# A change to a kernel

A Trainium2 kernel in Tile. Each change is traced through the code before it is run; then its result is given, and at the end why.

## The inputs

From the reference program:

~~~python
kernel_name = 'mk_xattn_ffn_d2_seqx_r4_9ff374'
~~~

The reference program's inputs, by name, type and shape:

~~~text
x: float32 [2, 512, 1024]
ctx_4096: float32 [2, 1024, 1024]
mask_BxSxS2_ff0: float32 [2, 512, 1024]
L0_xattn_x1_scale: float32 [1]
L0_xattn_x1_zp: float32 [1]
L0_xattn_x2_scale: float32 [1]
L0_xattn_x2_zp: float32 [1]
L0_ffn_W: float32 [1024, 1024]
L0_ffn_b: float32 [1024]
L0_ffn_A: float32 [8, 16, 1024]
L0_ffn_B: float32 [8, 1024, 16]
L0_ffn_router_W: float32 [8, 1024]
L0_ffn_router_b: float32 [8]
L1_xattn_wq: float32 [1024, 4096]
L1_xattn_wk: float32 [1024, 1024]
L1_xattn_wv: float32 [1024, 1024]
L1_xattn_wo: float32 [4096, 1024]
L1_ffn_W_up: float32 [1024, 1024]
L1_ffn_gate_w: float32 [4, 1024]
L1_ffn_expert_bias: float32 [4]
L1_ffn_lora_A: float32 [4, 8, 1024]
L1_ffn_lora_B: float32 [4, 1024, 8]
~~~

## The kernel

This version passes the check below.

~~~python
from contextlib import ExitStack
from itertools import chain
import numpy as np
import concourse.bass as bass
import concourse.tile as tile
from concourse import mybir
from concourse._compat import with_exitstack
from concourse.bass import ts
from concourse.masks import make_identity
F32 = mybir.dt.float32
BF16 = mybir.dt.bfloat16
AF = mybir.ActivationFunctionType
ALU = mybir.AluOpType
AX = mybir.AxisListType
P = 128
B, S, D = 2, 512, 1024
S2 = 1024
NH, NKV, DH = 32, 8, 128
GRP = NH // NKV
E0, R0 = 8, 16
E1, R1 = 4, 8
Q_START, Q_END = 179, S - 1
LORA_SCALING = 2.0
EPS = 1e-5
QMAX = 255.0
RND = 12582912.0
QMID = 128.0
NT = S // P
NC = D // P
NKT = S2 // P
HALF = 512
ATT_SCALE = float(np.float32(1.0) / np.sqrt(np.float32(DH)))
@with_exitstack
def decoder_kernel(
    ctx: ExitStack,
    tc: tile.TileContext,
    x_in: bass.AP,
    ctx_in: bass.AP,
    ctxT_in: bass.AP,
    maskT_in: bass.AP,
    qparams: dict,
    w0T: bass.AP,
    b0: bass.AP,
    a0T: bass.AP,
    bl0T: bass.AP,
    r0T: bass.AP,
    rb0: bass.AP,
    wq: bass.AP,
    wk: bass.AP,
    wv: bass.AP,
    wo: bass.AP,
    wupT: bass.AP,
    gaT: bass.AP,
    ebias: bass.AP,
    bl1T: bass.AP,
    cos_in: bass.AP,
    sin_in: bass.AP,
    out: bass.AP,
):
    nc = tc.nc
    const = ctx.enter_context(tc.tile_pool(name="const", bufs=1))
    sb = ctx.enter_context(tc.tile_pool(name="sb", bufs=1))
    ps = ctx.enter_context(tc.tile_pool(name="ps", bufs=2, space=bass.MemoryType.PSUM))
    dr = ctx.enter_context(tc.tile_pool(name="dr", bufs=1, space=bass.MemoryType.DRAM))
    n_tiles = [0]
    def new(shape, tag, bufs, dtype=F32):
        n_tiles[0] += 1
        return sb.tile(list(shape), dtype, tag=tag, name=f"{tag}_{n_tiles[0]}", bufs=bufs)
    def u8(shape, dtype=F32):
        return new(shape, "u8", 14, dtype)
    def u4(shape, dtype=F32):
        return new(shape, "u4", 17, dtype)
    def u2(shape, dtype=F32):
        return new(shape, "u2", 10, dtype)
    def small(shape):
        return new(shape, "small", 16)
    def ps_wide():
        n_tiles[0] += 1
        return ps.tile([P, D], F32, tag="wide", name=f"wide_{n_tiles[0]}", bufs=2)
    def ps_b(shape=(P, HALF), dtype=F32):
        n_tiles[0] += 1
        return ps.tile(list(shape), dtype, tag="b", name=f"b_{n_tiles[0]}", bufs=4)
    def ps_tr():
        return ps_b((P, 4, P))
    def spill(shape, name):
        return dr.tile(list(shape), F32, tag=name, name=name, bufs=1)
    ident = const.tile([P, P], F32, name="ident")
    make_identity(nc, ident)
    eps_t = const.tile([P, 1], F32, name="eps_t")
    nc.gpsimd.memset(eps_t, EPS)
    prefer = const.tile([P, E1], F32, name="prefer")
    for e in range(E1):
        nc.gpsimd.memset(prefer[:, e : e + 1], float(E1 - e))
    sel = const.tile([P, E0], F32, name="sel")
    nc.vector.tensor_reduce(sel, ident.rearrange("p (e r) -> p e r", r=R0), AX.X, ALU.add)
    qp = {}
    for name, ap in qparams.items():
        t = const.tile([P, 1], F32, name=f"qp_{name}")
        nc.gpsimd.dma_start(t, ap.partition_broadcast(P))
        qp[name] = t
    for side in ("x1", "x2"):
        t = const.tile([P, 1], F32, name=f"qp_inv_{side}")
        nc.vector.reciprocal(t, qp[f"{side}_scale"])
        qp[f"{side}_inv"] = t
    c_x1 = const.tile([P, 1], F32, name="c_x1")
    c_x2 = const.tile([P, 1], F32, name="c_x2")
    for c_t, side in ((c_x1, "x1"), (c_x2, "x2")):
        nc.vector.tensor_scalar(c_t, qp[f"{side}_zp"], -1.0, QMID, ALU.mult, ALU.add)
    kc2 = const.tile([P, 1], F32, name="kc2")
    nc.vector.tensor_scalar_mul(kc2, c_x2, float(D))
    s12 = const.tile([P, 1], F32, name="s12")
    nc.vector.tensor_tensor(s12, qp["x1_scale"], qp["x2_scale"], ALU.mult)
    ident_b = const.tile([P, P], BF16, name="ident_b")
    nc.vector.tensor_copy(ident_b, ident)
    ones_b = const.tile([P, P], BF16, name="ones_b")
    nc.vector.memset(ones_b, 1.0)
    rb_t = const.tile([P, E0], F32, name="rb_t")
    nc.gpsimd.dma_start(rb_t, rb0.partition_broadcast(P))
    eb_t = const.tile([P, E1], F32, name="eb_t")
    nc.gpsimd.dma_start(eb_t, ebias.partition_broadcast(P))
    r0_t = const.tile([P, NC, E0], F32, name="r0_t")
    nc.gpsimd.dma_start(r0_t, r0T.rearrange("(c p) e -> p c e", p=P))
    NGA = E1 + E1 * R1
    ga_t = const.tile([P, NC, NGA], F32, name="ga_t")
    nc.gpsimd.dma_start(ga_t, gaT.rearrange("(c p) e -> p c e", p=P))
    cos_t = [const.tile([P, HALF], F32, name="cos_t"), None]
    sin_t = [const.tile([P, HALF], F32, name="sin_t"), None]
    evac = [0]
    def copy_out(dst, src):
        evac[0] += 1
        if evac[0] % 2:
            nc.scalar.copy(dst, src)
        else:
            nc.vector.tensor_copy(dst, src)
    def layernorm(x_t):
        stats = small([P, 2, 6])
        for i in range(2):
            nc.vector.bn_stats(stats[:, i, :], x_t[:, ts(i, HALF)])
        mv = small([P, 2])
        nc.vector.bn_aggr(mv, stats)
        rstd = small([P, 1])
        nc.scalar.activation(rstd, mv[:, 1:2], AF.Sqrt, bias=eps_t)
        nc.vector.reciprocal(rstd, rstd)
        h = u4([P, D])
        nc.vector.tensor_scalar(h, x_t, mv[:, 0:1], rstd, ALU.subtract, ALU.mult)
        return h
    def quantized(dst, src, side):
        nc.vector.tensor_scalar(
            src, src, qp[f"{side}_inv"], qp[f"{side}_zp"], ALU.mult, ALU.add
        )
        nc.vector.tensor_scalar(src, src, 0.0, QMAX, ALU.max, ALU.min)
        nc.vector.tensor_scalar(dst, src, RND, RND + QMID, ALU.add, ALU.subtract)
    def transposed(src, dsts):
        tr = ps_wide().rearrange("p (i n) -> p i n", n=P)
        for i in range(NC):
            nc.tensor.transpose(tr[:, i, :], src[:, ts(i, P)], ident)
        nc.scalar.copy(dsts[0], tr[:, 0:4, :])
        nc.vector.tensor_copy(dsts[1], tr[:, 4:8, :])
    def rope(dst, acc, half, scale):
        rot = u2([P, HALF])
        nc.scalar.activation(rot[0:64, :], acc[64:128, :], AF.Copy, scale=scale)
        nc.scalar.activation(rot[64:128, :], acc[0:64, :], AF.Copy, scale=scale)
        nc.vector.scalar_tensor_tensor(
            dst, acc, scale, cos_t[half], ALU.mult, ALU.mult
        )
        nc.vector.tensor_tensor(rot, rot, sin_t[half], ALU.mult)
        nc.vector.tensor_tensor(dst, dst, rot, ALU.add)
    def left_sums(eng, a11, a12, a21, a22, fresh):
        s3, s2, s4 = fresh(), fresh(), fresh()
        eng.tensor_tensor(s3, a11, a21, ALU.subtract)
        eng.tensor_tensor(a21, a21, a22, ALU.add)
        eng.tensor_tensor(s2, a21, a11, ALU.subtract)
        eng.tensor_tensor(s4, a12, s2, ALU.subtract)
        return [a11, a12, s4, a22, a21, s2, s3]
    def right_sums(eng, b11, b12, b21, b22, fresh):
        t3, t2, t4 = fresh(), fresh(), fresh()
        eng.tensor_tensor(t3, b22, b12, ALU.subtract)
        eng.tensor_tensor(b12, b12, b11, ALU.subtract)
        eng.tensor_tensor(t2, b22, b12, ALU.subtract)
        eng.tensor_tensor(t4, b21, t2, ALU.subtract)
        return [b11, b21, b22, t4, b12, t2, t3]
    def seven(product, emit):
        banks = {}
        for i in (1, 2, 6, 7, 5, 4, 3):
            first = {2: 1, 4: 7, 3: 5}.get(i, i)
            if i == first:
                banks[i] = ps_b()
            acc = banks[first]
            product(i, acc, i == first)
            if i == 1:
                u, c22, c21 = u2([P, HALF]), None, None
                nc.scalar.copy(u, acc)
            elif i == 2:
                emit(0, 0, acc)
            elif i == 6:
                nc.vector.tensor_tensor(u, u, acc, ALU.add)
            elif i == 7:
                c22 = u2([P, HALF])
                nc.vector.tensor_tensor(c22, u, acc, ALU.add)
            elif i == 5:
                nc.vector.tensor_tensor(c22, c22, acc, ALU.add)
                emit(1, 1, c22)
            elif i == 4:
                c21 = u2([P, HALF])
                nc.vector.tensor_tensor(c21, u, acc, ALU.add)
                emit(1, 0, c21)
            else:
                nc.vector.tensor_tensor(u, u, acc, ALU.add)
                emit(0, 1, u)
            yield
    def seven_onto(product, place, order=(1, 6, 2, 7, 5, 4, 3)):
        banks = {}
        for i in order:
            first = {2: 1, 4: 7, 3: 5}.get(i, i)
            if i == first:
                banks[i] = ps_b()
            acc = banks[first]
            product(i, acc, i == first)
            if i == 1:
                u = u2([P, HALF])
                nc.scalar.copy(u, acc)
            elif i == 6:
                nc.vector.tensor_tensor(u, u, acc, ALU.add)
            else:
                c = place(*{2: (0, 0), 7: (1, 1), 5: (1, 1), 4: (1, 0), 3: (0, 1)}[i])
                nc.vector.tensor_tensor(c, c, acc, ALU.add)
                if i != 2 and i != 7:
                    nc.gpsimd.tensor_tensor(c, c, u, ALU.add)
            yield
    def pair(a, b):
        for _ in range(2):
            next(a)
            yield
            next(b)
            yield
        yield from a
        yield from b
    def weave(main, side, every, skip=0):
        for i, _ in enumerate(main):
            if i >= skip and (i - skip) % every == 0:
                next(side, None)
    def advance(stretches, n):
        for _ in range(n):
            next(stretches)
    def accumulate(acc, pairs, start):
        for k, (lhsT, rhs) in enumerate(pairs):
            nc.tensor.matmul(
                acc,
                lhsT,
                rhs,
                start=start and k == 0,
                stop=k == len(pairs) - 1,
                skip_group_check=True,
            )
    def quad_weights(dram, q):
        raw = []
        for mh in range(2):
            for ch in range(2):
                w = u4([P, 4, 256])
                nc.sync.dma_start(w, dram[q, mh, ch])
                raw.append(w)
        return quad_sums(raw)
    def quad_sums(raw):
        return left_sums(nc.vector, *raw, lambda: u4([P, 4, 256]))
    x = [None] * B
    def rows(b, t):
        return x[b][t // 2][:, t % 2, :]
    def halves():
        return [u8([P, 2, D]) for _ in range(2)]
    kT_d = [[spill([P, S2], f"kT{b}_{g}") for g in range(NKV)] for b in range(B)]
    v_d = [[spill([P, NKT, 256], f"v{b}_{g}") for g in range(NKV // 2)] for b in range(B)]
    x_d = [[spill([P, 2, D], f"x{b}_{i}") for i in range(2)] for b in range(B)]
    q_d = [[spill([P, S], f"q{b}_{hd}") for hd in range(NH)] for b in range(B)]
    wo_d = [{i: spill([P, 2, HALF], f"wo{g}_{i}") for i in (4, 5, 6, 7)} for g in range(NKV)]
    def context_quarter(b, ch, kh, queue):
        t = u8([P, 4, HALF])
        queue.dma_start(
            t,
            ctxT_in[b, ts(ch, 4 * P), ts(kh, HALF)].rearrange("(c p) n -> p c n", p=P),
        )
        return t
    def context_sums(quarters):
        return right_sums(nc.vector, *quarters, lambda: u8([P, 4, HALF]))
    def quantized_product(b):
        x[b] = halves()
        for t in range(NT):
            nc.sync.dma_start(rows(b, t), x_in[b, ts(t, P), :])
        q2 = [u8([P, 4, D], BF16) for _ in range(2)]
        for k in range(NKT):
            c_t = u4([P, D])
            nc.sync.dma_start(c_t, ctx_in[b, ts(k, P), :])
            quantized(q2[k // 4][:, k % 4, :], c_t, "x2")
            if k % 2:
                yield
        x1T = u8([P, NC, S], BF16)
        rsum, l1s = [], []
        def turned(t):
            tr = ps_wide().bitcast(BF16)[:, 0 : NC * P].rearrange("p (c n) -> p c n", c=NC)
            for c in range(NC):
                nc.tensor.transpose(tr[:, c, :], l1s[t][:, ts(c, P)], ident_b)
            copy_out(x1T[:, :, ts(t, P)], tr)
        for t in range(NT):
            h = layernorm(rows(b, t))
            l1 = u2([P, D], BF16)
            quantized(l1, h, "x1")
            r = small([P, 1])
            nc.scalar.activation(h, l1, AF.Copy, accum_out=r)
            nc.vector.tensor_scalar(r, r, c_x2, None, ALU.mult)
            rsum.append(r)
            l1s.append(l1)
            if t:
                turned(t - 1)
            yield
        turned(NT - 1)
        cs = ps_wide()
        for n in range(2):
            for k in range(NKT):
                nc.tensor.matmul(
                    cs[:, ts(n, HALF)],
                    ones_b,
                    q2[k // 4][:, k % 4, ts(n, HALF)],
                    start=(k == 0),
                    stop=(k == NKT - 1),
                )
        csum = u4([P, D])
        nc.vector.tensor_scalar(csum, cs, kc2, c_x1, ALU.add, ALU.mult)
        yield
        for t in range(NT):
            acc = ps_wide()
            for n in range(2):
                for c in range(NC):
                    nc.tensor.matmul(
                        acc[:, ts(n, HALF)],
                        x1T[:, c, ts(t, P)],
                        q2[c // 4][:, c % 4, ts(n, HALF)],
                        start=(c == 0),
                        stop=(c == NC - 1),
                    )
            y = u4([P, D])
            nc.vector.scalar_tensor_tensor(y, acc, rsum[t], csum, ALU.add, ALU.add)
            xs = rows(b, t)
            nc.vector.scalar_tensor_tensor(xs, y, s12, xs, ALU.mult, ALU.add)
            yield
    def keys(b, q, ctx_ops, w):
        def group(m):
            def product(i, acc, start):
                accumulate(
                    acc,
                    [(w[i - 1][:, c, ts(m, P)], ctx_ops[i - 1][:, c, :]) for c in range(4)],
                    start,
                )
            def emit(i, j, src):
                dst = u2([P, HALF]) if (i, j) == (0, 0) else src
                rope(dst, src, j, 1.0)
                nc.sync.dma_start(kT_d[b][4 * q + 2 * i + m][:, ts(j, HALF)], dst)
            return seven(product, emit)
        return pair(group(0), group(1))
    def values(b, q, ctx_ops, w):
        def blocks(kp):
            def product(i, acc, start):
                for n in range(2):
                    accumulate(
                        acc[:, ts(n, 256)],
                        [
                            (ctx_ops[i - 1][:, c, ts(2 * kp + n, P)], w[i - 1][:, c, :])
                            for c in range(4)
                        ],
                        start and n == 0,
                    )
            def emit(i, j, src):
                if (i, j) == (0, 0):
                    dst = u2([P, HALF])
                    nc.scalar.copy(dst, src)
                    src = dst
                nc.sync.dma_start(
                    v_d[b][2 * q + i][:, 4 * j + 2 * kp : 4 * j + 2 * kp + 2, :],
                    src.rearrange("p (k n) -> p k n", k=2),
                )
            return seven(product, emit)
        return pair(blocks(0), blocks(1))
    def transposed_norm(b, places):
        h = None
        for t in range(NT + 1):
            ahead = layernorm(rows(b, t)) if t < NT else None
            if t:
                transposed(h, [places[j][t - 1] for j in range(2)])
            h = ahead
            yield
    def normed(b, tile, n):
        if n == 2:
            hs = [tile([P, 4, S]) for _ in range(2)]
            quarters = [[hs[ch][:, :, ts(th, 256)] for ch in range(2)] for th in range(2)]
        else:
            quarters = [[tile([P, 4, 256]) for _ in range(2)] for _ in range(2)]
        steps = transposed_norm(
            b,
            [[quarters[t // 2][j][:, :, ts(t % 2, P)] for t in range(NT)] for j in range(2)],
        )
        return quarters, steps
    def token_sums(quarters, fresh):
        return left_sums(
            nc.vector, quarters[0][0], quarters[0][1], quarters[1][0], quarters[1][1], fresh
        )
    def chunk(quarters, c, t):
        return quarters[t // 2][c // 4][:, c % 4, ts(t % 2, P)]
    def matrix(dram, tile, n):
        parts = []
        for i in range(4 // n):
            quarters = []
            for ch in range(2):
                for nh in range(2):
                    t = tile([P, n, HALF])
                    nc.sync.dma_start(
                        t,
                        dram[4 * P * ch + n * P * i : 4 * P * ch + n * P * (i + 1), ts(nh, HALF)].rearrange(
                            "(c p) n -> p c n", p=P
                        ),
                    )
                    quarters.append(t)
            parts.append(right_sums(nc.vector, *quarters, lambda: tile([P, n, HALF])))
        return lambda i, c: parts[c // n][i - 1][:, c % n, :]
    def linear(b, h_ops, w_ops, tT, bl):
        def blocks(s):
            lora = {2: (0, 0), 4: (1, 0), 5: (1, 1), 3: (2, 1)}
            def product(i, acc, start):
                pairs = [
                    (h_ops[i - 1][:, c, ts(s, P)], w_ops(i, c))
                    for c in range(4)
                ]
                if i in lora:
                    th, nh = lora[i]
                    pairs.append((tT()[th][:, ts(s, P)], bl[:, ts(nh, HALF)]))
                accumulate(acc, pairs, start)
            return seven_onto(
                product,
                lambda i, j: rows(b, 2 * i + s)[:, ts(j, HALF)],
                (1, 2, 6, 7, 5, 4, 3),
            )
        return pair(blocks(0), blocks(1))
    def split_tokens(tT, diff):
        nc.vector.tensor_tensor(diff, tT[:, 0:256], tT[:, 256:S], ALU.subtract)
        return tT[:, 0:256], tT[:, 256:S], diff
    def routed(b, quarters, a_t, b_t, result):
        for t in range(NT):
            nc.gpsimd.tensor_tensor(rows(b, t), rows(b, t), b_t, ALU.add)
        qm = small([P, 2, NC])
        for j in range(2):
            cs = slice(4 * j, 4 * j + 4)
            nc.vector.tensor_reduce(
                qm[:, 0, cs], quarters[0][j][:, :, Q_START:], AX.X, ALU.add
            )
            nc.vector.tensor_reduce(
                qm[:, 1, cs], quarters[1][j][:, :, : Q_END - 256], AX.X, ALU.add
            )
        nc.vector.tensor_tensor(qm[:, 0, :], qm[:, 0, :], qm[:, 1, :], ALU.add)
        nc.vector.tensor_scalar_mul(qm[:, 0, :], qm[:, 0, :], 1.0 / (Q_END - Q_START))
        yield
        yield
        racc = ps_b()
        for c in range(NC):
            nc.tensor.matmul(
                racc[:, :E0],
                qm[:, 0, c : c + 1].to_broadcast([P, P]),
                r0_t[:, c, :],
                start=(c == 0),
                stop=(c == NC - 1),
            )
        lg = small([P, E0])
        nc.vector.tensor_tensor(lg, racc[:, :E0], rb_t, ALU.add)
        nmx = small([P, 1])
        nc.vector.tensor_reduce(nmx, lg, AX.X, ALU.max, negate=True)
        ssum = small([P, 1])
        nc.scalar.activation(lg, lg, AF.Exp, bias=nmx, accum_out=ssum)
        nc.vector.reciprocal(ssum, ssum)
        nc.vector.tensor_tensor(lg, lg, sel, ALU.mult)
        rt = small([P, 1])
        nc.vector.tensor_reduce(rt, lg, AX.X, ALU.add)
        nc.vector.tensor_scalar(rt, rt, ssum, LORA_SCALING, ALU.mult, ALU.mult)
        yield
        yield
        yield
        tacc = ps_b()
        for th in range(2):
            for c in range(NC):
                nc.tensor.matmul(
                    tacc[:, ts(th, 256)],
                    a_t[:, c, :],
                    quarters[th][c // 4][:, c % 4, :],
                    start=(c == 0),
                    stop=(c == NC - 1),
                )
        tT, diff = u2([P, S]), u2([P, 256])
        nc.vector.tensor_scalar(tT, tacc, rt, None, ALU.mult)
        result[b] = split_tokens(tT, diff)
        yield
    def queries(q, h_ops, w):
        def head(m):
            def product(i, acc, start):
                accumulate(
                    acc,
                    [(w[i - 1][:, c, ts(m, P)], h_ops[i - 1][:, c, :]) for c in range(4)],
                    start,
                )
            def emit(i, j, src):
                dst = u2([P, HALF]) if (i, j) == (0, 0) else src
                rope(dst, src, 0, ATT_SCALE)
                nc.sync.dma_start(q_d[j][4 * q + 2 * i + m], dst)
            return seven(product, emit)
        return head(0), head(1)
    def output_sums(g):
        raw = []
        for kh in range(2):
            t = u8([P, 2, 2, HALF])
            nc.sync.dma_start(
                t,
                wo[ts(2 * g + kh, 2 * P), :].rearrange("(i p) (j n) -> p j i n", p=P, j=2),
            )
            raw.append(t)
        sums = u8([P, 2, 2, HALF])
        places = iter([sums[:, 0], sums[:, 1], raw[1][:, 0]])
        ops = right_sums(
            nc.vector, raw[0][:, 0], raw[0][:, 1], raw[1][:, 0], raw[1][:, 1], lambda: next(places)
        )
        for i in (4, 5, 6, 7):
            nc.sync.dma_start(wo_d[g][i], ops[i - 1])
    def output_operand(g, i):
        t = u4([P, 2, HALF])
        if i < 4:
            kh, nh = {1: (0, 0), 2: (1, 0), 3: (1, 1)}[i]
            nc.sync.dma_start(
                t,
                wo[ts(2 * g + kh, 2 * P), ts(nh, HALF)].rearrange("(i p) n -> p i n", p=P),
            )
        else:
            nc.sync.dma_start(t, wo_d[g][i])
        return t
    def over_partitions(src, op, negate=False):
        src = src.rearrange("p (q t) -> p t q", t=NT)
        tr = ps_wide()[:, 0:HALF].rearrange("p (t q) -> p t q", t=NT)
        for t in range(NT):
            nc.tensor.transpose(tr[:, t, :], src[:, t, :], ident)
        r = small([P, NT])
        nc.vector.tensor_reduce(r, tr, AX.X, op, negate=negate)
        return r
    def to_row(col):
        n_tiles[0] += 1
        row = dr.tile([S], F32, tag="row", name=f"row_{n_tiles[0]}", bufs=8)
        nc.scalar.dma_start(row.rearrange("(p t) -> p t", t=NT), col)
        return row
    def from_row(row):
        t = u2([P, S])
        nc.scalar.dma_start(t, row.partition_broadcast(P))
        return t
    mask = [None] * 4
    class Head:
        def __init__(self, n, kv, oT):
            self.b, self.hd = n // NH, n % NH
            self.kT, self.v = kv
            self.oT = oT
            self.qT = u2([P, S])
            nc.sync.dma_start(self.qT, q_d[self.b][self.hd])
            self.e = []
        def scores(self, j):
            if j % 2 == 0:
                self.e.append(u8([P, 4, S]))
            sc = ps_wide()
            for n in range(2):
                nc.tensor.matmul(
                    sc[:, ts(n, HALF)],
                    self.kT[:, ts(2 * j + n, P)],
                    self.qT,
                    start=True,
                    stop=True,
                )
            if self.hd == 0:
                mask[j] = u4([P, 2, S])
                nc.sync.dma_start(
                    mask[j],
                    maskT_in[self.b, ts(j, 2 * P), :].rearrange("(k p) q -> p k q", p=P),
                )
            js = slice(2 * (j % 2), 2 * (j % 2) + 2)
            nc.vector.tensor_tensor(
                self.e[j // 2][:, js, :], sc.rearrange("p (k q) -> p k q", k=2), mask[j], ALU.add
            )
        def tree(self):
            e = self.e
            m = self.m = u4([P, 2, S])
            nc.vector.tensor_tensor(m, e[0][:, 0:2, :], e[0][:, 2:4, :], ALU.max)
            yield
            nc.vector.tensor_tensor(m, m, e[1][:, 0:2, :], ALU.max)
            yield
            nc.vector.tensor_tensor(m, m, e[1][:, 2:4, :], ALU.max)
            yield
            nc.vector.tensor_tensor(m[:, 0, :], m[:, 0, :], m[:, 1, :], ALU.max)
            yield
        def turn_maximum(self):
            self.nmx = over_partitions(self.m[:, 0, :], ALU.max, True)
            self.nmx = to_row(self.nmx)
        def turn_sum(self):
            den = over_partitions(self.d[:, 0, :], ALU.add)
            nc.vector.reciprocal(den, den)
            self.den = to_row(den)
        def place_maximum(self):
            self.nmf = ps_b()
            nc.scalar.copy(self.nmf, self.nmx)
        def exponential(self, j):
            e = self.e[j]
            nc.vector.tensor_tensor(
                e, e, self.nmf.unsqueeze(1).to_broadcast([P, 4, S]), ALU.add
            )
            nc.scalar.activation(e, e, AF.Exp)
            if j == 0:
                d = self.d = u4([P, 2, S])
                nc.gpsimd.tensor_tensor(d, e[:, 0:2, :], e[:, 2:4, :], ALU.add)
            else:
                d = self.d
                nc.gpsimd.tensor_tensor(d, d, e[:, 0:2, :], ALU.add)
                nc.gpsimd.tensor_tensor(d, d, e[:, 2:4, :], ALU.add)
                nc.gpsimd.tensor_tensor(d[:, 0, :], d[:, 0, :], d[:, 1, :], ALU.add)
        def attend(self, j):
            if j == 0:
                self.acc = ps_b()
            for k in range(4 * j, 4 * j + 4):
                nc.tensor.matmul(
                    self.acc,
                    self.v[:, k, :],
                    self.e[j][:, k % 4, :],
                    start=(k == 0),
                    stop=(k == NKT - 1),
                )
            if j:
                nc.scalar.copy(self.oT, self.acc)
        def normalize(self):
            nc.gpsimd.tensor_tensor(self.oT, self.oT, self.den, ALU.mult)
    def projection(b, o_ops, w_ops):
        for s in range(2):
            def product(i, acc, start):
                accumulate(
                    acc,
                    [(o_ops[i - 1][:, h, ts(s, P)], w_ops[i][:, h, :]) for h in range(2)],
                    start,
                )
            yield from seven_onto(product, lambda i, j: rows(b, 2 * i + s)[:, ts(j, HALF)])
    def attention(extra):
        total = B * NH
        heads, outs, kv = {}, {}, {}
        stretches = iter(())
        def begin(n):
            if n >= total:
                return
            gg = n // GRP
            if gg not in kv:
                b, g = gg // NKV, gg % NKV
                kT = u4([P, S2])
                nc.sync.dma_start(kT, kT_d[b][g])
                v = u4([P, NKT, DH])
                nc.sync.dma_start(v, v_d[b][g // 2][:, :, ts(g % 2, DH)])
                kv[gg] = kT, v
                outs[gg] = u8([P, GRP, S])
            heads[n] = Head(n, kv[gg], outs[gg][:, n % GRP, :])
        begin(0)
        for n in range(-2, total + GRP + 1):
            new, mid, old = heads.get(n + 2), heads.get(n + 1), heads.get(n)
            begin(n + 3)
            if new:
                for j in range(4):
                    new.scores(j)
            yield
            if n - 1 in heads:
                heads.pop(n - 1).normalize()
            if n == 2:
                w_ops = {i: output_operand(0, i) for i in (1, 6, 2, 7, 5, 4, 3)}
            if n == GRP - 1 or n == NH:
                x[n // NH] = halves()
                for t, d in zip(x[n // NH], x_d[n // NH]):
                    nc.sync.dma_start(t, d)
            if GRP <= n <= total and n % GRP == 0:
                oT = outs.pop(n // GRP - 1)
                sums = u8([P, 3, 2, 256])
                places = iter(range(3))
                o_ops = left_sums(
                    nc.gpsimd,
                    oT[:, 0:2, 0:256],
                    oT[:, 2:4, 0:256],
                    oT[:, 0:2, 256:S],
                    oT[:, 2:4, 256:S],
                    lambda: sums[:, next(places)],
                )
                following = n // GRP - 1, o_ops
            tree = new.tree() if new else iter(())
            k = (n - 1) % GRP
            if n > GRP and k == 0:
                gg, o_ops = following
                stretches = projection(gg // NKV, o_ops, dict(w_ops))
            for _ in range(3 + k % 2):
                next(tree, None)
                next(stretches, None)
            if n > GRP and gg + 1 < B * NKV:
                for i in {2: (1, 6, 2), 3: (7, 5, 4, 3)}.get(k, ()):
                    w_ops[i] = output_operand((gg + 1) % NKV, i)
            for _ in range(extra.pop(n, 0)):
                next(tree, None)
                next(extra["products"])
            for _ in tree:
                pass
            yield
            if old:
                old.turn_sum()
                old.attend(0)
            if mid:
                mid.place_maximum()
                mid.exponential(0)
            if old:
                old.den = from_row(old.den)
            if new:
                new.turn_maximum()
            if mid:
                mid.exponential(1)
            if new:
                new.nmx = from_row(new.nmx)
            if old:
                old.attend(1)
            yield
    def gated(quarters):
        zT, diff = u2([P, S]), u2([P, 256])
        gaccs = []
        for t in range(NT):
            if t % 2 == 0:
                gacc2 = ps_b((P, 2, 256))
            gacc = gacc2[:, t % 2]
            for c in range(NC):
                nc.tensor.matmul(
                    gacc[:, :NGA],
                    chunk(quarters, c, t),
                    ga_t[:, c, :],
                    start=(c == 0),
                    stop=(c == NC - 1),
                )
            gaccs.append(gacc)
        zs = []
        for t, gacc in enumerate(gaccs):
            lg = small([P, E1])
            nc.vector.tensor_tensor(lg, gacc[:, :E1], eb_t, ALU.add)
            mx = small([P, 1])
            nc.vector.tensor_reduce(mx, lg, AX.X, ALU.max)
            nc.vector.tensor_scalar(lg, lg, mx, None, ALU.is_equal)
            nc.vector.tensor_tensor(lg, lg, prefer, ALU.mult)
            nc.vector.tensor_reduce(mx, lg, AX.X, ALU.max)
            nc.vector.tensor_scalar(lg, lg, mx, None, ALU.is_equal)
            if t % 2 == 0:
                z2 = u2([P, 2, P])
                nc.gpsimd.memset(z2, 0.0)
            z = z2[:, t % 2]
            nc.vector.tensor_tensor(
                z[:, : E1 * R1].rearrange("p (e r) -> p e r", r=R1),
                gacc[:, E1:NGA].rearrange("p (e r) -> p e r", r=R1),
                lg.unsqueeze(2).to_broadcast([P, E1, R1]),
                ALU.mult,
            )
            zs.append(z)
        yield
        tr = ps_tr()
        for t, z in enumerate(zs):
            nc.tensor.transpose(tr[:, t, :], z, ident)
        nc.vector.tensor_copy(zT, tr.rearrange("p t n -> p (t n)"))
        yield split_tokens(zT, diff)
    ctx.enter_context(tc.manual_schedule(engines={mybir.EngineType.PE}))
    wk_raw, ctx_raw = [], [None] * 4
    for i, (wh, ch, kh) in enumerate((((0, 0), 0, 0), ((0, 1), 1, 0), ((1, 1), 0, 1), ((1, 0), 1, 1))):
        w = u4([P, 4, 256])
        (nc.sync if i % 2 else nc.scalar).dma_start(w, wk[0, wh[0], wh[1]])
        t = u8([P, 4, HALF])
        src = ctxT_in[0, ts(ch, 4 * P), ts(kh, HALF)].rearrange("(c p) n -> p c n", p=P)
        nc.scalar.dma_start(t[:, 0:2, :], src[:, 0:2, :])
        nc.sync.dma_start(t[:, 2:4, :], src[:, 2:4, :])
        wk_raw.append(w)
        ctx_raw[2 * ch + kh] = t
    wk_raw[2:] = wk_raw[3], wk_raw[2]
    late = u4([P, 2, HALF])
    nc.sync.dma_start(cos_t[0], cos_in[:, 0:HALF])
    nc.sync.dma_start(sin_t[0], sin_in[:, 0:HALF])
    nc.sync.dma_start(late[:, 0, :], cos_in[:, HALF:S2])
    nc.sync.dma_start(late[:, 1, :], sin_in[:, HALF:S2])
    cos_t[1], sin_t[1] = late[:, 0, :], late[:, 1, :]
    side = chain(quantized_product(0), quantized_product(1))
    for b in range(B):
        if b == 0:
            w = quad_sums(wk_raw)
        else:
            ctx_raw = [context_quarter(1, ch, kh, nc.scalar) for ch in range(2) for kh in range(2)]
            w = quad_weights(wk, 0)
        ctx_ops = context_sums(ctx_raw)
        for i, stage in enumerate((keys, values, keys, values)):
            main = stage(b, i // 2, ctx_ops, w)
            weave(main, side, 2, 10 if b == 0 and i == 0 else 0)
            if i < 3:
                w = quad_weights((wk, wv)[(i + 1) % 2], (i + 1) // 2)
            if i == 1 and b == 1:
                for _ in side:
                    pass
                ab_t = u8([P, 2, D])
                a_t, b_t = ab_t[:, 0].rearrange("p (c m) -> p c m", c=NC), ab_t[:, 1]
                nc.sync.dma_start(a_t, a0T.rearrange("(c p) m -> p c m", p=P))
                nc.gpsimd.dma_start(b_t, b0.partition_broadcast(P))
                tT = [None] * B
                hs, steps = normed(0, u8, 2)
                side = chain(steps, routed(0, hs, a_t, b_t, tT))
    for _ in side:
        pass
    def eights():
        places = (t[:, 2 * i : 2 * i + 2, :] for t in (u8([P, 4, S]), u8([P, 4, S])) for i in range(2))
        return lambda: next(places).rearrange("p c (i n) -> p (c i) n", i=2)
    hb = [[], []]
    def query_norm(b):
        hb[b] = [u8([P, 4, S]) for _ in range(2)]
        return transposed_norm(
            b, [[hb[b][j][:, :, ts(t, P)] for t in range(NT)] for j in range(2)]
        )
    bl_t = u8([P, D])
    nc.sync.dma_start(bl_t, bl0T)
    w_ops = matrix(w0T, u4, 2)
    for b in range(B):
        main = linear(b, token_sums(hs, eights()), w_ops, lambda: tT[b], bl_t)
        if b == 0:
            hs, steps = normed(1, u8, 2)
            side = chain(steps, routed(1, hs, a_t, b_t, tT))
        else:
            side = query_norm(0)
        weave(main, side, 1 + b, 3)
        for _ in side:
            pass
    def put_away(b):
        for t, d in zip(x[b], x_d[b]):
            nc.sync.dma_start(d, t)
    put_away(0)
    w = [quad_weights(wq, 0), quad_weights(wq, 1)]
    side = query_norm(1)
    h_ops = [hb[0][0], hb[0][1]] + [None] * 5
    early = [head for q in range(2) for head in queries(q, h_ops, w[q])]
    for _ in range(2):
        for head in early:
            next(head)
            next(side, None)
    put_away(1)
    h_ops[:] = right_sums(
        nc.vector, hb[0][0], hb[1][0], hb[0][1], hb[1][1], lambda: u8([P, 4, HALF])
    )
    for q in range(NH // 4):
        heads = early[2 * q : 2 * q + 2] if q < 2 else queries(q, h_ops, w)
        main = chain(*heads) if q < 2 else pair(*heads)
        for g in ((0,), (1,), (2,), (3,), (4,), (5,), (6, 7), ())[q]:
            output_sums(g)
        if q < NH // 4 - 1:
            for _ in main:
                pass
            if q > 0:
                w = quad_weights(wq, q + 1)
    steps = attention({-2: 3, -1: 3, 0: 2, 1: 2, 2: 2, 3: 2, "products": main})
    with tc.manual_schedule(
        engines={
            mybir.EngineType.DVE,
            mybir.EngineType.Activation,
            mybir.EngineType.Pool,
        }
    ):
        for _ in range(3 * (B * NH + 2) - 6):
            next(steps)
    hs, norms = normed(0, u4, 4)
    for _ in range(6):
        next(norms, None)
        next(steps)
    gates = gated(hs)
    next(gates)
    for _ in range(2):
        next(steps)
    bl_t = u4([P, D])
    nc.sync.dma_start(bl_t, bl1T)
    w_ops = matrix(wupT, u8, 4)
    zTs = [None, None]
    main = linear(0, token_sums(hs, lambda: u4([P, 4, 256])), w_ops, lambda: zTs[0], bl_t)
    advance(main, 2)
    zTs[0] = next(gates)
    advance(main, 2)
    for _ in range(3):
        next(steps)
    advance(main, 3)
    for _ in steps:
        pass
    hs, norms = normed(1, u4, 4)
    weave(main, norms, 1, 2)
    for _ in norms:
        pass
    for t in range(NT):
        nc.sync.dma_start(out[0, ts(t, P), :], rows(0, t))
    gates = gated(hs)
    next(gates)
    main = linear(1, token_sums(hs, lambda: u4([P, 4, 256])), w_ops, lambda: zTs[1], bl_t)
    advance(main, 2)
    zTs[1] = next(gates)
    for _ in main:
        pass
    for t in range(NT):
        nc.sync.dma_start(out[1, ts(t, P), :], rows(1, t))
def rope_tables():
    inv = (1.0 / np.float32(10000.0) ** (np.arange(0, DH, 2, dtype=np.float32) / DH)).astype(
        np.float32
    )
    ang = np.arange(S2, dtype=np.float32)[None, :] * inv[:, None]
    cos, sin = np.cos(ang), np.sin(ang)
    return (
        np.ascontiguousarray(np.concatenate([cos, cos]), np.float32),
        np.ascontiguousarray(np.concatenate([-sin, sin]), np.float32),
    )
def kernel(**inputs):
    import concourse.bacc as bacc
    from concourse.bass_utils import run_bass_kernel_spmd
    a = {k: np.asarray(v) for k, v in inputs.items()}
    cos, sin = rope_tables()
    lora1 = np.zeros((P, D), np.float32)
    lora1[: E1 * R1] = a["L1_ffn_lora_B"].transpose(0, 2, 1).reshape(E1 * R1, D)
    def by_quad(w):
        n = w.shape[1] // HALF
        return w.reshape(2, 4, P, n, 2, HALF // 2).transpose(3, 4, 0, 2, 1, 5)
    given = {
        "x_in": a["x"],
        "ctx_in": a["ctx_4096"],
        "ctxT_in": a["ctx_4096"].transpose(0, 2, 1),
        "maskT_in": a["mask_BxSxS2_ff0"].transpose(0, 2, 1),
        "x1_scale": a["L0_xattn_x1_scale"],
        "x1_zp": a["L0_xattn_x1_zp"],
        "x2_scale": a["L0_xattn_x2_scale"],
        "x2_zp": a["L0_xattn_x2_zp"],
        "w0T": a["L0_ffn_W"].T,
        "b0": a["L0_ffn_b"],
        "a0T": a["L0_ffn_A"].reshape(E0 * R0, D).T,
        "bl0T": a["L0_ffn_B"].transpose(0, 2, 1).reshape(E0 * R0, D),
        "r0T": a["L0_ffn_router_W"].T,
        "rb0": a["L0_ffn_router_b"],
        "wq": by_quad(a["L1_xattn_wq"]),
        "wk": by_quad(a["L1_xattn_wk"]),
        "wv": by_quad(a["L1_xattn_wv"]),
        "wo": a["L1_xattn_wo"],
        "wupT": a["L1_ffn_W_up"].T,
        "gaT": np.concatenate(
            [a["L1_ffn_gate_w"].T, a["L1_ffn_lora_A"].reshape(E1 * R1, D).T], axis=1
        ),
        "ebias": a["L1_ffn_expert_bias"],
        "bl1T": lora1,
        "cos_in": cos,
        "sin_in": sin,
    }
    nc = bacc.Bacc("TRN2", target_bir_lowering=False, num_devices=1)
    arrays, aps = {}, {}
    for name, arr in given.items():
        arr = np.ascontiguousarray(arr)
        arrays[f"in_{name}_dram"] = arr
        aps[name] = nc.dram_tensor(
            f"in_{name}_dram", arr.shape, mybir.dt.from_np(arr.dtype), kind="ExternalInput"
        ).ap()
    qparams = {k: aps.pop(k) for k in ("x1_scale", "x1_zp", "x2_scale", "x2_zp")}
    y = nc.dram_tensor("out_0_dram", (B, S, D), F32, kind="ExternalOutput").ap()
    with tile.TileContext(nc) as tc:
        decoder_kernel(tc, qparams=qparams, out=y, **aps)
    r = run_bass_kernel_spmd(nc, [arrays], core_ids=[0])
    return r.results[0]["out_0_dram"]
~~~

## The check

Each version is built for the chip and then run in the instruction-level simulator with its race detector on. The run must end, and the outputs must be finite and agree with the reference within bounds. A version can fail by a data race, a semaphore race, a deadlock, NaN or inf, wrong values, a read of memory that it has not written, or a refusal by the build. The simulator fills memory that was never written with NaN and refuses most reads of bytes that still belong to an earlier tile. Tile gives a tile its slot at its first write; tiles of one tag take their slots in the order in which the code first writes them, while other ready work may be reordered; a deadlock over slots is found when the kernel is built.

## Change 1, to the kernel above

~~~diff
--- before.py
+++ after.py
@@ -132,18 +132,32 @@
             nc.scalar.copy(dst, src)
         else:
             nc.vector.tensor_copy(dst, src)
-    def layernorm(x_t):
+    def moments(x_t, mv):
         stats = small([P, 2, 6])
         for i in range(2):
             nc.vector.bn_stats(stats[:, i, :], x_t[:, ts(i, HALF)])
+        nc.vector.bn_aggr(mv, stats)
+    def scaled(x_t, mean, rstd):
+        h = u4([P, D])
+        nc.vector.tensor_scalar(h, x_t, mean, rstd, ALU.subtract, ALU.mult)
+        return h
+    def layernorm(x_t):
         mv = small([P, 2])
-        nc.vector.bn_aggr(mv, stats)
+        moments(x_t, mv)
         rstd = small([P, 1])
         nc.scalar.activation(rstd, mv[:, 1:2], AF.Sqrt, bias=eps_t)
         nc.vector.reciprocal(rstd, rstd)
-        h = u4([P, D])
-        nc.vector.tensor_scalar(h, x_t, mv[:, 0:1], rstd, ALU.subtract, ALU.mult)
-        return h
+        return scaled(x_t, mv[:, 0:1], rstd)
+    def all_moments(b):
+        mv, ready = small([P, NT, 2]), []
+        for t in range(NT):
+            moments(rows(b, t), mv[:, t, :])
+            yield ready
+        rstd = small([P, NT])
+        nc.scalar.activation(rstd, mv[:, :, 1], AF.Sqrt, bias=eps_t)
+        nc.vector.reciprocal(rstd, rstd)
+        ready += [(mv[:, t, 0:1], rstd[:, t : t + 1]) for t in range(NT)]
+        yield ready
     def quantized(dst, src, side):
         nc.vector.tensor_scalar(
             src, src, qp[f"{side}_inv"], qp[f"{side}_zp"], ALU.mult, ALU.add
@@ -166,19 +180,21 @@
         nc.vector.tensor_tensor(rot, rot, sin_t[half], ALU.mult)
         nc.vector.tensor_tensor(dst, dst, rot, ALU.add)
     def left_sums(eng, a11, a12, a21, a22, fresh):
-        s3, s2, s4 = fresh(), fresh(), fresh()
-        eng.tensor_tensor(s3, a11, a21, ALU.subtract)
-        eng.tensor_tensor(a21, a21, a22, ALU.add)
-        eng.tensor_tensor(s2, a21, a11, ALU.subtract)
+        s1, s2 = fresh(), fresh()
+        eng.tensor_tensor(s1, a21, a22, ALU.add)
+        eng.tensor_tensor(s2, s1, a11, ALU.subtract)
+        eng.tensor_tensor(a21, a11, a21, ALU.subtract)
+        s4 = fresh()
         eng.tensor_tensor(s4, a12, s2, ALU.subtract)
-        return [a11, a12, s4, a22, a21, s2, s3]
+        return [a11, a12, s4, a22, s1, s2, a21]
     def right_sums(eng, b11, b12, b21, b22, fresh):
-        t3, t2, t4 = fresh(), fresh(), fresh()
-        eng.tensor_tensor(t3, b22, b12, ALU.subtract)
-        eng.tensor_tensor(b12, b12, b11, ALU.subtract)
-        eng.tensor_tensor(t2, b22, b12, ALU.subtract)
+        t1, t2 = fresh(), fresh()
+        eng.tensor_tensor(t1, b12, b11, ALU.subtract)
+        eng.tensor_tensor(t2, b22, t1, ALU.subtract)
+        eng.tensor_tensor(b12, b22, b12, ALU.subtract)
+        t4 = fresh()
         eng.tensor_tensor(t4, b21, t2, ALU.subtract)
-        return [b11, b21, b22, t4, b12, t2, t3]
+        return [b11, b21, b22, t4, t1, t2, b12]
     def seven(product, emit):
         banks = {}
         for i in (1, 2, 6, 7, 5, 4, 3):
@@ -354,7 +370,7 @@
                 rope(dst, src, j, 1.0)
                 nc.sync.dma_start(kT_d[b][4 * q + 2 * i + m][:, ts(j, HALF)], dst)
             return seven(product, emit)
-        return pair(group(0), group(1))
+        return group(0), group(1)
     def values(b, q, ctx_ops, w):
         def blocks(kp):
             def product(i, acc, start):
@@ -377,16 +393,18 @@
                     src.rearrange("p (k n) -> p k n", k=2),
                 )
             return seven(product, emit)
-        return pair(blocks(0), blocks(1))
-    def transposed_norm(b, places):
+        return blocks(0), blocks(1)
+    def transposed_norm(b, places, ready=None):
         h = None
         for t in range(NT + 1):
-            ahead = layernorm(rows(b, t)) if t < NT else None
+            ahead = None
+            if t < NT:
+                ahead = scaled(rows(b, t), *ready[t]) if ready else layernorm(rows(b, t))
             if t:
                 transposed(h, [places[j][t - 1] for j in range(2)])
             h = ahead
             yield
-    def normed(b, tile, n):
+    def normed(b, tile, n, ready=None):
         if n == 2:
             hs = [tile([P, 4, S]) for _ in range(2)]
             quarters = [[hs[ch][:, :, ts(th, 256)] for ch in range(2)] for th in range(2)]
@@ -395,6 +413,7 @@
         steps = transposed_norm(
             b,
             [[quarters[t // 2][j][:, :, ts(t % 2, P)] for t in range(NT)] for j in range(2)],
+            ready,
         )
         return quarters, steps
     def token_sums(quarters, fresh):
@@ -493,7 +512,7 @@
         nc.vector.tensor_scalar(tT, tacc, rt, None, ALU.mult)
         result[b] = split_tokens(tT, diff)
         yield
-    def queries(q, h_ops, w):
+    def queries(q, h_ops, w, later=None):
         def head(m):
             def product(i, acc, start):
                 accumulate(
@@ -501,10 +520,15 @@
                     [(w[i - 1][:, c, ts(m, P)], h_ops[i - 1][:, c, :]) for c in range(4)],
                     start,
                 )
-            def emit(i, j, src):
+            def finish(i, j, src):
                 dst = u2([P, HALF]) if (i, j) == (0, 0) else src
                 rope(dst, src, 0, ATT_SCALE)
                 nc.sync.dma_start(q_d[j][4 * q + 2 * i + m], dst)
+            def emit(i, j, src):
+                if later is None:
+                    finish(i, j, src)
+                else:
+                    later.append(lambda: finish(i, j, src))
             return seven(product, emit)
         return head(0), head(1)
     def output_sums(g):
@@ -693,22 +717,23 @@
                 gg, o_ops = following
                 stretches = projection(gg // NKV, o_ops, dict(w_ops))
             for _ in range(3 + k % 2):
+                next(stretches, None)
                 next(tree, None)
-                next(stretches, None)
             if n > GRP and gg + 1 < B * NKV:
                 for i in {2: (1, 6, 2), 3: (7, 5, 4, 3)}.get(k, ()):
                     w_ops[i] = output_operand((gg + 1) % NKV, i)
             for _ in range(extra.pop(n, 0)):
+                next(extra["products"])
                 next(tree, None)
-                next(extra["products"])
             for _ in tree:
                 pass
             yield
+            if mid:
+                mid.place_maximum()
             if old:
                 old.turn_sum()
                 old.attend(0)
             if mid:
-                mid.place_maximum()
                 mid.exponential(0)
             if old:
                 old.den = from_row(old.den)
@@ -720,6 +745,9 @@
                 new.nmx = from_row(new.nmx)
             if old:
                 old.attend(1)
+            for act in extra["later"]:
+                act()
+            extra["later"].clear()
             yield
     def gated(quarters):
         zT, diff = u2([P, S]), u2([P, 256])
@@ -765,36 +793,61 @@
         nc.vector.tensor_copy(zT, tr.rearrange("p t n -> p (t n)"))
         yield split_tokens(zT, diff)
     ctx.enter_context(tc.manual_schedule(engines={mybir.EngineType.PE}))
-    wk_raw, ctx_raw = [], [None] * 4
-    for i, (wh, ch, kh) in enumerate((((0, 0), 0, 0), ((0, 1), 1, 0), ((1, 1), 0, 1), ((1, 0), 1, 1))):
-        w = u4([P, 4, 256])
-        (nc.sync if i % 2 else nc.scalar).dma_start(w, wk[0, wh[0], wh[1]])
-        t = u8([P, 4, HALF])
-        src = ctxT_in[0, ts(ch, 4 * P), ts(kh, HALF)].rearrange("(c p) n -> p c n", p=P)
-        nc.scalar.dma_start(t[:, 0:2, :], src[:, 0:2, :])
-        nc.sync.dma_start(t[:, 2:4, :], src[:, 2:4, :])
-        wk_raw.append(w)
-        ctx_raw[2 * ch + kh] = t
-    wk_raw[2:] = wk_raw[3], wk_raw[2]
-    late = u4([P, 2, HALF])
+    wk_raw = [[u4([P, 4, 256]) for _ in range(4)] for _ in range(2)]
+    ctx_raw = [u8([P, 4, HALF]) for _ in range(4)]
+    def load_weight(q, mh, ch):
+        nc.sync.dma_start(wk_raw[q][2 * mh + ch], wk[q, mh, ch])
+    def load_context(queue, ch, kh, cs):
+        queue.dma_start(
+            ctx_raw[2 * ch + kh][:, cs, :],
+            ctxT_in[0, ts(ch, 4 * P), ts(kh, HALF)].rearrange("(c p) n -> p c n", p=P)[:, cs, :],
+        )
+    for c in range(4):
+        cs = slice(c, c + 1)
+        nc.sync.dma_start(wk_raw[0][0][:, cs, :], wk[0, 0, 0][:, cs, :])
+        load_context(nc.scalar, 0, 0, cs)
+    load_weight(0, 0, 1)
+    load_context(nc.scalar, 1, 0, slice(0, 2))
+    load_context(nc.sync, 1, 0, slice(2, 4))
+    load_weight(1, 0, 0)
+    load_weight(1, 0, 1)
     nc.sync.dma_start(cos_t[0], cos_in[:, 0:HALF])
     nc.sync.dma_start(sin_t[0], sin_in[:, 0:HALF])
+    for ch in range(2):
+        load_weight(0, 1, ch)
+        load_context(nc.sync, ch, 1, slice(0, 4))
+    late = u4([P, 2, HALF])
     nc.sync.dma_start(late[:, 0, :], cos_in[:, HALF:S2])
     nc.sync.dma_start(late[:, 1, :], sin_in[:, HALF:S2])
     cos_t[1], sin_t[1] = late[:, 0, :], late[:, 1, :]
+    for ch in range(2):
+        load_weight(1, 1, ch)
+    w = [list(raw) + [None] * 3 for raw in wk_raw]
+    for q in range(2):
+        w[q][2:4] = None, None
+    ctx_ops = [ctx_raw[0], ctx_raw[2]] + [None] * 5
+    first = [keys(0, q, ctx_ops, w[q]) for q in range(2)]
+    for q in range(2):
+        for _ in range(2):
+            for g in first[q]:
+                next(g)
+    ctx_ops[:] = context_sums(ctx_raw)
+    for q in range(2):
+        w[q][:] = quad_sums(wk_raw[q])
     side = chain(quantized_product(0), quantized_product(1))
     for b in range(B):
-        if b == 0:
-            w = quad_sums(wk_raw)
-        else:
+        if b == 1:
             ctx_raw = [context_quarter(1, ch, kh, nc.scalar) for ch in range(2) for kh in range(2)]
             w = quad_weights(wk, 0)
-        ctx_ops = context_sums(ctx_raw)
-        for i, stage in enumerate((keys, values, keys, values)):
-            main = stage(b, i // 2, ctx_ops, w)
-            weave(main, side, 2, 10 if b == 0 and i == 0 else 0)
-            if i < 3:
-                w = quad_weights((wk, wv)[(i + 1) % 2], (i + 1) // 2)
+            ctx_ops = context_sums(ctx_raw)
+        for i, stage in enumerate((keys, keys, values, values)):
+            if b == 0 and i < 2:
+                main = chain(*first[i])
+            else:
+                main = pair(*stage(b, i % 2, ctx_ops, w))
+            weave(main, side, 2, 6 if b == 0 and i == 0 else 0)
+            if i < 3 and (b, i) != (0, 0):
+                w = quad_weights((wk, wv)[(i + 1) // 2], (i + 1) % 2)
             if i == 1 and b == 1:
                 for _ in side:
                     pass
@@ -845,8 +898,13 @@
     h_ops[:] = right_sums(
         nc.vector, hb[0][0], hb[1][0], hb[0][1], hb[1][1], lambda: u8([P, 4, HALF])
     )
+    later = []
     for q in range(NH // 4):
-        heads = early[2 * q : 2 * q + 2] if q < 2 else queries(q, h_ops, w)
+        heads = (
+            early[2 * q : 2 * q + 2]
+            if q < 2
+            else queries(q, h_ops, w, later if q == NH // 4 - 1 else None)
+        )
         main = chain(*heads) if q < 2 else pair(*heads)
         for g in ((0,), (1,), (2,), (3,), (4,), (5,), (6, 7), ())[q]:
             output_sums(g)
@@ -855,7 +913,8 @@
                 pass
             if q > 0:
                 w = quad_weights(wq, q + 1)
-    steps = attention({-2: 3, -1: 3, 0: 2, 1: 2, 2: 2, 3: 2, "products": main})
+    extra = {n: 2 for n in range(-2, 5)}
+    steps = attention({**extra, "products": main, "later": later})
     with tc.manual_schedule(
         engines={
             mybir.EngineType.DVE,
@@ -863,9 +922,18 @@
             mybir.EngineType.Pool,
         }
     ):
-        for _ in range(3 * (B * NH + 2) - 6):
+        for _ in range(3 * (B * NH - 5)):
             next(steps)
-    hs, norms = normed(0, u4, 4)
+        stats = all_moments(0)
+        for _ in range(NT):
+            for _ in range(2):
+                next(steps)
+            ready = next(stats)
+            next(steps)
+        next(stats)
+        for _ in range(3):
+            next(steps)
+    hs, norms = normed(0, u4, 4, ready)
     for _ in range(6):
         next(norms, None)
         next(steps)
~~~

### Trace

1. The diff, hunk by hunk.
 - `layernorm` is split into `moments` and `scaled`. `all_moments` adds `small` tiles [P,4,2] and [P,4].
 - `left_sums` and `right_sums`: two fresh tiles first, an in-place difference, then the third fresh tile.
 - `keys` and `values` return two generators instead of a `pair`.
 - `transposed_norm` and `normed` take `ready`.
 - `queries` takes `later`, which defers `rope` and the `q_d` store.
 - `attention`: products and stretches go before tree steps, `place_maximum` before `turn_sum`, and deferred acts run at the end of each trip.
 - Head of the kernel: new load order, four key groups begun early, and stage order keys, keys, values, values.
 - Tail: `extra` becomes 2 for n = -2..4, and the statistics of batch 0 are computed inside the last attention trips.

2. Sums. The left side gives s1 = a21+a22, s2 = s1-a11, a21 becomes a11-a21, s4 = a12-s2, returned as `[a11, a12, s4, a22, s1, s2, a21]`. The places match the old values. The right side gives t1 = b12-b11, t2 = b22-t1, b12 becomes b22-b12, t4 = b21-t2, again the same. In `output_sums` the third place is `raw[1][:, 0]`, which is b21. t4 overwrites it at equal indices, and only ops 4..7 are stored. Closed.

3. Early keys. Does a product meet a `None` or an overwritten operand? Products 1 and 2 read `w[q][0]`, `w[q][1]`, `ctx_raw[0]` and `ctx_raw[2]`. The sums write only `raw[2]` and `ctx_raw[1]` in place. `ctx_ops[:] =` and `w[q][:] =` fill the same list objects before product 6. All four (ch, kh) context tiles and all eight weights are loaded, and `cos_t[1]` is set before any half-1 rope. The four early groups take bank 1 each and free it at product 2, so 4 "b" slots suffice.

4. Slots at the head. u4 holds 8 raw + `late` + 6 sums = 15, plus one `c_t` = 16 of 17. Stage 0 advances `side` only at i = 6 and 8, so nothing larger comes. u8 holds 7 context tiles, `x[0]` 2, `q2` 2 and `x1T` 1 = 12. With `x[1]` live in batch 1 it is 14 of 14. Weights follow wk0, wk1, wv0, wv1 through `(wk, wv)[(i + 1) // 2], (i + 1) % 2`. Closed.

5. Statistics. Steps taken: 3·59 = 177, then 4·3, then 3, which is 192, equal to 3·66-6. Is `x[0]` final by then? The last batch-0 projection runs over n = 33..36, well before trip 57. `ready` is one list, filled on the fifth `next(stats)`. `mv[:, t, 0:1]` and `rstd[:, t : t + 1]` are [P,1]. Closed.

6. Deferred acts. `lambda: finish(i, j, src)` closes over the parameters of one `emit` call, so nothing is rebound. The two bank-1 tiles live until the end of n = -1, beside one `nmf`: 3 of 4. At n = 3 the banks of b7 and b5, `nmf` and `acc` make 4 of 4. u2 peaks near 8 of 10. The stores of heads 28..31 are done at n = 4, before `begin` reads them at n = 25. Closed.

7. Last product pair against u4. `extra` totals 7·2 = 14, which is the length of `pair`. Order: n=-2: a1 b1; -1: a2 b2; 0: a6 a7; 1: a5 a4; 2: a3 b6; 3: b7 b5; 4: b4 b3. The old split had 10 products done before n = 2; the new one has 8. The weights `w` are seven u4 tiles, each released after head b's product with that index. Does `w_ops` at n = 2 still fit?

8. u4 live on entering the `w_ops` line at n = 2:
 - `mask` 4, needed by every head of the batch.
 - kT1 and v1, loaded by `begin(4)` at n = 1. kT0 died with head 3's scores.
 - v0, needed until head 3 attends at n = 3.
 - one `d`, of head 2, read by `turn_sum` at n = 2.
 - `w`: products 1 and 2 are released, five remain (3, 4, 5, 6, 7).
 The total is 4+2+1+1+5 = 13. `w_ops = {... output_operand(0, i) ...}` then asks for 7, giving 20 against 17 slots.

9. Exceeding 17 in code order is not by itself a stop, since the loads can wait while the engines go on. The next u4 tile in code order is `m = self.m = u4([P, 2, S])` of head 4, in the tree of the same trip. Tiles of one tag are first written in code order, so `m` waits for all seven `w_ops`. With `m` the demand is 21, so 4 releases are needed first.

10. What can be released without `m`? PE is in `manual_schedule`, so it runs in code order: a3, b6 (releases weight 6), then the transposes of `turn_sum` (release `d`), `attend(0)` of head 2, and then `turn_maximum`, whose transposes read `self.m[:, 0, :]`. That is two releases. The remaining demand is mask 4 + kT1, v1, v0 3 + weights 7, 5, 4, 3 (4) + `w_ops` 7 + `m` 1 = 19 > 17. The next weight release needs b7, which stands in trip n = 3, behind `turn_maximum` on PE. v0 likewise needs head 3's `attend` in trip 3.

11. Does the same count explain why the earlier kernel builds? There the entry to n = 2 has weights 7, 5, 4, 3 live, and b7 and b5 run in that trip on PE before `turn_maximum`. Demand at `m` is 4+3+2+7+1 = 17, exactly the slots. The `d` of head 3 then takes the slot that `m` leaves after its transposes, as PE needs nothing from that `d` first. The count agrees with the passing code, and the new split misses it by two.

12. Can the swapped order help? Issuing `next(extra["products"])` before `next(tree, None)` changes the order on DVE within the trip, but the trip still holds only a3 and b6. Moving `place_maximum` frees no u4 tile. The cycle stands: `m` waits for `w_ops` slots, these wait for b7 on PE, b7 waits behind the transpose of `m`.

13. Weighing. Values, early operands, PSUM banks and statistics close. The u4 cycle at n = 2 does not depend on timing: it follows from the fixed PE order and the slot order of one tag. The forecast is a deadlock over slots, found when the kernel is built.

Verdict before the run: it deadlocks (chance of passing: 7 in 100).

### Result

The version deadlocked.

~~~text
DeadlockException: Deadlock detected!
Tile u4_834_4326 (needed by I-4327, InstDMACopy from kernel.py::554) is waiting for a slot of tag 'u4' of pool 'sb' (bufs=17); all of that tag's slots are held by u4_726_3961, u4_727_3963, u4_728_3965, u4_730_3970, u4_732_3976, u4_738_3987, u4_740_3993, u4_743_4000, u4_745_4006, u4_795_4192, u4_796_4194, u4_828_4314, u4_829_4316, u4_830_4318, u4_831_4320, u4_832_4322, u4_833_4324.
If the tiles on a line above must be live at the same time, raise bufs= for their tag or give some of them another tag.
  line 1030, in kernel: with tile.TileContext(nc) as tc:
~~~

## Trying a fix

Steps 8 to 10 found it. `u4_834` is the seventh `w_ops` tile; `u4_828` to `u4_833` are the other six, and `u4_726`, `u4_727`, `u4_728`, `u4_730` are weights 7, 4, 5, 3. The projection first reads `w_ops` at n = 5, so its loads can follow b7 and b5.

~~~diff
--- before.py
+++ after.py
@@ -693,5 +693,5 @@
             if n - 1 in heads:
                 heads.pop(n - 1).normalize()
-            if n == 2:
+            if n == GRP:
                 w_ops = {i: output_operand(0, i) for i in (1, 6, 2, 7, 5, 4, 3)}
             if n == GRP - 1 or n == NH:
~~~

At n = 4 the live `u4` tiles are four masks, kT1, v1, weights 4 and 3, and head 4's `d`: nine. Seven `w_ops` and `m` make exactly 17, with no later release needed. Trip 2 peaks near 14. `u8` reaches 13 of 14 at n = 3. At n = 5 the count in code order is 16, as in the passing kernel. The risk is a hidden fault in the deferred acts, the new head or the tail statistics. Chance of passing: 85 in 100.

The patched version passed the check.

The run confirms that moving the load of `w_ops` removes the deadlock; the patched version was not run on a chip. The patch cures the fault and keeps every part of change 1. It gives up two trips of lead for these loads. Putting the third product back into trips -2 and -1 of `extra` would be another place (not run). No run shows the slot counts given with the patch, or tests any hunk alone.

## Why change 1 failed

A tile of a tag may not be first written ahead of an earlier tile of that tag. That is the check's slot order; the code's `manual_schedule` fixes the order on PE. A release that stands on PE behind a later tile's use therefore cannot serve an earlier tile. Before change 1, products 7 and 5 of the second head ran in trip 2 ahead of the transposes of `turn_maximum`, so the preload at n == 2 had its slots. Change 1 moved both products to trip 3, behind those transposes.

On a chip. The build stops while the instructions are being ordered, so no program exists and nothing reaches a chip.

The trace in hindsight. Steps 7 to 10 decided it, and the run of the patched version bears them out. Step 10's 19 includes `m`; the build already stops one tile earlier, at 18.

Step 4 is false in "plus one `c_t` = 16 of 17": each `next(side)` there writes two `c_t`, four over stage 0. They still fit, because by i = 6 only nine of the 15 are left in code order: `late`, three of `w[0]` and five of `w[1]`.

Step 12 is false in saying that the swap changes the order on DVE in the trip n = 2. There k is 1, so `range(3 + k % 2)` runs all four tree steps before the products, and `stretches` is empty. The swap changes nothing in that trip, and the step's conclusion stands.

The patched version keeps the sums, the early keys, the deferred acts, the early statistics and the `extra` of change 1. Its pass therefore supports steps 2, 3 and 5, and step 6 on the closures, the deferred stores and the fit of the banks.

To carry over. When a change moves the last use of a tile past first writes of other tiles of its tag, recount the live tiles at those writes. Check whether an engine held in code order reaches the releasing instruction before it needs a later tile of that tag.
